# A change to a kernel

A Trainium2 kernel in raw Bass. Each change is traced through the code before it is run; then its result is given, and at the end why.

## The inputs

The reference program's inputs, by name, type and shape:

~~~text
x: float32 [4, 256, 256]
ctx_1024: float32 [4, 256, 128]
L0_xattn_in_proj_w: float32 [256, 128]
L0_xattn_conv_w: float32 [256, 1, 4]
L0_xattn_conv_b: float32 [256]
L0_xattn_x_proj_w: float32 [40, 256]
L0_xattn_dt_proj_w: float32 [256, 8]
L0_xattn_dt_proj_b: float32 [256]
L0_xattn_A_log: float32 [256, 16]
L0_xattn_D: float32 [256]
L0_ffn_router_w: float32 [64, 256]
L0_ffn_w_gate: float32 [64, 128, 256]
L0_ffn_w_up: float32 [64, 128, 256]
L0_ffn_w_down: float32 [64, 256, 128]
~~~

## The kernel

This version passes the check below. Parts that the changes do not touch are left out, as marked.

~~~python
from contextlib import ExitStack
import numpy as np
import concourse.bass as bass
from concourse import mybir
F32 = mybir.dt.float32
BF16 = mybir.dt.bfloat16
U32 = mybir.dt.uint32
U16 = mybir.dt.uint16
ALU = mybir.AluOpType
ACT = mybir.ActivationFunctionType
AX_X = mybir.AxisListType.X
P = 128
NB, L, DM, DI = 4, 256, 128, 256
H = 256
NS, KC, R = 16, 4, 8
E, TOPK, I = 64, 8, 128
C2 = DI // P
T = NB * L
NT = T // P
HN = NS // 2
STEPS = NB * C2 * 2
# ... lines 22 to 29 stand in the diff
SLOTS = E * CAP
OVER = SLOTS + E * T
KEY = 1 << 17
SPARE = T
WROW = 2 * C2 * I + H
# ... lines 35 to 37 left out
def consts():
    one = 0x3F80
    sel = np.zeros((96, 2 * NS, P), np.uint16)
# ... lines 41 to 44 left out
    tri = np.triu(ones, 1)
# ... lines 46 to 48 left out
    return {
        "c_sel": sel.reshape(96, -1),
        "c_tri": np.concatenate([tri, ones], 1),
        "c_ident": np.eye(P, dtype=np.float32),
        "c_place": np.ascontiguousarray(np.stack([over, base], 1).reshape(P, -1)),
    }
def program(nc, d, out):
    with ExitStack() as ctx:
        def sb(name, shape, dt=F32):
            return ctx.enter_context(nc.sbuf_tensor(name, shape, dt))
        def sem(name):
            return ctx.enter_context(nc.semaphore(name))
# ... lines 61 to 66 stand in the diff
        tri = sb("tri", [P, 2, P], BF16)
        ident = sb("ident", [P, P])
        place = sb("place", [P, 2, C2 * E])
        ctx_pad = sb("ctx_pad", [P, NB, L + KC - 1])
        in_proj = sb("in_proj", [P, C2, DM])
        vecs = sb("vecs", [P, C2, KC + 3 + NS])
        xp_w = sb("xp_w", [P, C2, 104])
        dt_w = sb("dt_w", [104, DI])
        rt_w = sb("rt_w", [P, C2, E])
        scaled = sb("scaled", [P, C2, KC, DM])
        conv_w = sb("conv_w", [P, C2, KC, P])
        a_exp = sb("a_exp", [P, C2, NS])
        a_neg = sb("a_neg", [P, C2, NS])
        x_sb = sb("x_sb", [P, NT, H])
        x2 = sb("x2", [P, NT, H])
        rows = sb("rows", [P, NT, ROW])
        hT = sb("hT", [P, C2, L])
        fill = sb("fill", [HALF, 2, ROW])
        u = sb("u", [P, NB, C2, L])
        bc = sb("bc", [96, NB, L], BF16)
        bc_rest = sb("bc_rest", [96, L])
        dt_low = sb("dt_low", [104, NB, L])
        dt_pos = sb("dt_pos", [P, C2, L])
        dt_abs = sb("dt_abs", [P, C2, L])
        dt_e = sb("dt_e", [P, C2, L])
        dt_ln = sb("dt_ln", [P, C2, L])
        dt_t = sb("dt_t", [P, C2, L])
        dt = sb("dt", [P, 2, C2, L])
        du = sb("du", [P, 2, C2, L])
# ... lines 96 to 100 left out
        mv = sb("mv", [P, NT, 2])
        var = sb("var", [P, NT, 1])
        rstd = sb("rstd", [P, NT, 1])
        newton = sb("newton", [P, NT, 1])
        nmr = sb("nmr", [P, NT, 1])
# ... lines 106 to 108 left out
        mv2 = sb("mv2", [P, C2, 2])
        rstd2 = sb("rstd2", [P, C2, 1])
        nmr2 = sb("nmr2", [P, C2, 1])
        var2 = sb("var2", [P, C2, 1])
        newton2 = sb("newton2", [P, C2, 1])
# ... lines 114 to 136 left out
        TH = T // 2
        hT_all = c_sb[:].rearrange("p a n l -> p (a n l)")[:, 0:C2 * T].rearrange("p (c t) -> p c t", c=C2)
        sg_all = c_sb[:].rearrange("p a n l -> p (a n l)")[:, C2 * T:C2 * T + T].rearrange("p (q t) -> p q t", q=2)
        mid_all = c_sb[:].rearrange("p a n l -> p (a n l)")[:, C2 * T + T:C2 * T + 2 * T].rearrange(
            "p (q t) -> p q t", q=2)
        w_tok = sb("w_tok", [P, 2, NT])
# ... lines 143 to 148 stand in the diff
        dve_seq = sem("dve_seq")
        scaled_ready, taps_ready, conv_w_ready = sem("scaled_ready"), sem("taps_ready"), sem("conv_w_ready")
        act_seq, a_ready, s_ident = sem("act_seq"), sem("a_ready"), sem("s_ident")
        xc_ready, u_ready = sem("xc_ready"), sem("u_ready")
        xdbl_ready, low_ready, bc_ready, dtv_ready = (
            sem(n) for n in ("xdbl_ready", "low_ready", "bc_ready", "dtv_ready"))
        act_soft, soft_used, soft_ready, pool_seq, dt_ready = (
            sem(n) for n in ("act_soft", "soft_used", "soft_ready", "pool_seq", "dt_ready"))
        dA_ready, scan_done = sem("dA_ready"), sem("scan_done")
        b_ready, b_used, c_ready, c_copied = sem("b_ready"), sem("b_used"), sem("c_ready"), sem("c_copied")
        hc_pool, hc_dve, y_added = sem("hc_pool"), sem("hc_dve"), sem("y_added")
        z_stats, gz_ready = sem("z_stats"), sem("gz_ready")
# ... lines 161 to 168 stand in the diff
        weights_ready = sem("weights_ready")
        sent = sem("sent")
        count_ready, flag_ready = sem("count_ready"), sem("flag_ready")
        w_loaded = [sem(f"w_loaded{i}") for i in range(RING)]
        xs_loaded = [sem(f"xs_loaded{i}") for i in range(RING)]
        added = [sem(f"added{i}") for i in range(RING)]
        xT_psum, xT_ready, gu_ready, sg_ready, mid_ready, y_ready, y_scaled, ws_ready = (
            sem(n) for n in ("xT_psum", "xT_ready", "gu_ready", "sg_ready", "mid_ready", "y_ready", "y_scaled", "ws_ready"))
        s_back, total_ready, s_out = [sem(f"s_back{i}") for i in range(2)], sem("total_ready"), sem("s_out")
        dn_w = [sem(f"dn_w{i}") for i in range(2)]
        dn_tp, dn_t, dn_wt, dn_g, dn_s, dn_m, dn_y, dn_acc = (
            sem(n) for n in ("dn_tp", "dn_t", "dn_wt", "dn_g", "dn_s", "dn_m", "dn_y", "dn_acc"))
        CB, DTB, DD, AL = KC, KC + 1, KC + 2, KC + 3
# ... lines 182 to 184 left out
        x_rows = d["x"].rearrange("b l h -> (b l) h").rearrange("(t p) h -> p t h", p=P)
        def step_of(s):
            return s // SPB, (s // 2) % C2, s % 2
        block = ctx.enter_context(nc.Block())
        @block.sync
        def _(sp):
            for name, tile in (("in_proj", in_proj), ("vecs", vecs)):
# ... lines 192 to 204 stand in the diff
                src = fill[:].rearrange("p j f -> p (j f)").unsqueeze(1).to_broadcast([HALF, n, 2 * ROW])
                sp.dma_start(slot_view[q * n:(q + 1) * n].rearrange("e p j f -> p e (j f)"),
                             src).then_inc(fill_done, 16)
            for s in range(2):
                sp.dma_start(sums[s].rearrange("(r p) h -> p r h", p=64),
                             fill[0:64, 0, 0:H].unsqueeze(1).to_broadcast([64, (T + CAP) // 64, H]),
                             ).then_inc(fill_done, 16)
            for i in range(RING):
                sp.dma_start(w_ring[:, i, :], expert_w[i]).then_inc(w_loaded[i], 16)
            sp.wait_ge(flag_ready, 1)
            overflow = sp.value_load(flag[0:1, 0:1], min_val=0, max_val=1)
            with sp.If(overflow):
                for i in range(RING):
                    sp.wait_ge(w_loaded[i], 16)
# ... lines 219 to 231 left out
            with sp.Else():
# ... lines 233 to 246 left out
                for i in range(RING):
                    sp.wait_ge(added[i], 32 * (E // RING))
                for q in range(2):
                    for s in range(2):
                        src = sums[s][q * (T // 2):(q + 1) * (T // 2), :].rearrange("(t p) h -> p t h", p=P)
                        sp.dma_start(back[q][:, s], src).then_inc(s_back[q], 16)
                for q in range(2):
                    sp.wait_ge(total_ready, q + 1)
                    sp.dma_start(out_rows[:, q * (NT // 2):(q + 1) * (NT // 2), :],
                                 x2[:, q * (NT // 2):(q + 1) * (NT // 2), :]).then_inc(s_out, 16)
                sp.wait_ge(s_out, 32)
        @block.tensor
# ... lines 259 to 277 stand in the diff
                mm.then_inc(xdbl_ready, 1)
            def prep_dt(b):
# ... lines 280 to 334 stand in the diff
                                          yg[:, c, lc * P:(lc + 1) * P], ident[:])
                mm.then_inc(yT_ready, 1)
            def turn_h(b):
                pe.wait_ge(h_ready, b + 1)
                for lc in range(C2):
                    for c in range(C2):
                        mm = pe.transpose(ps_post[:, c * L + lc * P:c * L + (lc + 1) * P],
                                          rows[:, 2 * b + lc, c * P:(c + 1) * P], ident[:])
# ... lines 343 to 348 stand in the diff
                                       hT[:, c, lc * P:(lc + 1) * P], rt_w[:, c, :],
                                       start=(c == 0), stop=(c == C2 - 1))
                mm.then_inc(logits_ready, 1)
            def ranks(b):
                pe.wait_ge(mask_ready, b + 1)
                strict, ones = tri[:, 0, :], tri[:, 1, :]
                for lc in range(C2):
                    o = ps_post[:, 256 + lc * E:256 + (lc + 1) * E]
                    pe.matmul(o, strict, mask[:, lc, :], start=True, stop=False)
                    mm = pe.matmul(o, ones, seen[:], start=False, stop=(lc == 0))
                    if lc:
                        mm = pe.matmul(o, ones, mask[:, 0, :], start=False, stop=True)
                mm.then_inc(rank_ready, 1)
            pe.wait_ge(scaled_ready, 2)
            pe.wait_ge(s_ident, 16)
            for c in range(C2):
                for k in range(KC):
                    mm = pe.transpose(ps[:, 6 + c, k * P:(k + 1) * P], scaled[:, c, k, :], ident[:])
# ... lines 367 to 403 stand in the diff
            ranks(NB - 1)
            pe.wait_ge(place_ready, NB)
            pe.matmul(ps_post[:, 0:E], tri[:, 1, :], seen[:], start=True, stop=True).then_inc(count_ready, 1)
            def turn(e, i, g):
# ... lines 408 to 410 left out
                for j in range(2):
                    for c in range(C2):
                        mm = pe.transpose(ps[:, i % 2, c * CAP + j * HALF:c * CAP + (j + 1) * HALF],
                                          xs[:, i, j, c * P:(c + 1) * P], ident[0:HALF, 0:HALF])
                mm.then_inc(xT_psum, 1)
            def gate_up(e, i, g):
# ... lines 417 to 420 left out
                for m in range(2):
                    for c in range(C2):
                        w = w_ring[:, i, (m * C2 + c) * I:(m * C2 + c + 1) * I]
                        mm = pe.matmul(ps[:, 2 + i % 2, m * 256:m * 256 + CAP], w, xT[:, i % 2, c, :],
                                       start=(c == 0), stop=(c == C2 - 1))
                mm.then_inc(gu_ready, 1)
            def down(e, i, g):
# ... lines 428 to 430 left out
                for j in range(2):
                    mm = pe.matmul(ps[0:HALF, 4 + i % 2, j * H:(j + 1) * H],
# ... lines 433 to 437 left out
            with pe.If(overflow):
                for t in range(NT):
                    if t >= 2:
                        pe.wait_ge(dn_t, t - 1)
                    for c in range(C2):
                        mm = pe.transpose(ps[:, t % 2, c * P:(c + 1) * P], rows[:, t, c * P:(c + 1) * P], ident[:])
                    mm.then_inc(dn_tp, 1)
                pe.wait_ge(dn_t, NT)
                def dense_expert(e, i, g):
                    pe.wait_ge(dn_w[i], 16 * (g + 1))
                    for q in range(2):
                        if not (isinstance(e, int) and e == 0):
                            pe.wait_ge(dn_m, 2 * e + q - 1)
                        for m in range(2):
                            for c in range(C2):
                                w = w_ring[:, i, (m * C2 + c) * I:(m * C2 + c + 1) * I]
                                mm = pe.matmul(ps[:, 2 * q + m, :], w, hT_all[:, c, q * TH:(q + 1) * TH],
                                               start=(c == 0), stop=(c == C2 - 1))
                        mm.then_inc(dn_g, 1)
                    for q in range(2):
# ... lines 458 to 460 left out
                        for t in range(NT // 2):
                            mm = pe.matmul(ps[:, 4 + 2 * q + t // 2, t % 2 * H:(t % 2 + 1) * H],
# ... lines 463 to 487 left out
        def _(act):
            def copy_c(b, n0, n1):
                for g in range(n0, n1):
                    if g == 0 and b >= 2:
                        act.wait_ge(hc_pool, SPB * (b - 1))
# ... lines 493 to 501 stand in the diff
                last.then_inc(u_ready, 1)
            def silu_z(b):
                if b == 0:
                    act.wait_ge(z_stats, 1)
                for c in range(C2):
                    t = 2 * b + c
                    last = act.activation(gz[:, b, c, :], x_sb[:, t, :], ACT.Silu, bias=nmr[:, t, :],
                                          scale=rstd[:, t, :])
                last.then_inc(gz_ready, 1)
            def prep_low(b):
                act.wait_ge(xdbl_ready, b + 1)
                act.activation(dt_low[96:96 + R, b, :], ps[96:96 + R, XDBL_BANK[b], 0:L],
                               ACT.Copy).then_inc(low_ready, 1)
            def prep_soft(b):
                act.wait_ge(dtv_ready, b + 1)
                if b >= 1:
                    act.wait_ge(dt_ready, 2 * b)
                src = ps[:, 0, :] if b == 0 else ps_prep
                for c in range(C2):
                    last = act.activation(dt_abs[:, c, :], src[:, c * L:(c + 1) * L], ACT.Abs,
                                          bias=vecs[:, c, DTB:DTB + 1])
                last.then_inc(act_soft, 1)
                for c in range(C2):
                    last = act.activation(dt_pos[:, c, :], src[:, c * L:(c + 1) * L], ACT.Relu,
                                          bias=vecs[:, c, DTB:DTB + 1])
                last.then_inc(soft_used, 1)
                act.wait_ge(act_soft, 2 * b + 1)
# ... lines 529 to 535 stand in the diff
                    act.wait_ge(edges, 1)
# ... lines 537 to 610 stand in the diff
                if not (isinstance(e, int) and e < 2):
                    act.wait_ge(mid_ready, e - 1)
                act.activation(sg[:, i % 2, :], ps[:, 2 + i % 2, 0:CAP], ACT.Silu).then_inc(sg_ready, 1)
            def scale_y(e, i, g):
# ... lines 615 to 618 left out
                for j in range(2):
                    last = act.activation(y_sb[:, i, j, :], ps[0:HALF, 4 + i % 2, j * H:(j + 1) * H],
                                          ACT.Copy, scale=w_slot[:, i, j:j + 1])
                last.then_inc(y_scaled, 1)
# ... lines 623 to 645 left out
        @block.gpsimd
        def _(pool):
            pool.iota(fill[:, :, ROW - 1].bitcast(U32), [[1, 2]], base=SPARE, channel_multiplier=2).then_inc(fill_made, 1)
# ... lines 649 to 659 stand in the diff
                pool.wait_ge(dt_ready, 2 * b + 1)
                pool.tensor_tensor(du[:, b % 2], dt[:, b % 2], u[:, b], ALU.mult).then_inc(dt_ready, 1)
            def times_c(s):
                b, c, h = step_of(s)
                pool.wait_ge(scan_done, s + 1)
                pool.wait_ge(c_copied, b * HN + (h + 1) * HN // 2)
                n = pool_states(s)
                a = hs[:, s % 2, HN - n:HN, :]
                pool.tensor_tensor(a, a, c_sb[:, b % 2, (h + 1) * HN - n:(h + 1) * HN, :],
                                   ALU.mult).then_inc(hc_pool, 1)
            def send(b, lo, hi):
                if lo == 0:
                    pool.wait_ge(place_ready, b + 1)
                    pool.wait_ge(weights_ready, b + 1)
                    if b == 0:
                        pool.wait_ge(fill_done, 16 * 6)
                        pool.wait_ge(id_made, 2)
                for k in range(lo, hi):
                    t = 2 * b + k // TOPK
                    pool.indirect_dma_start(
# ... lines 680 to 697 stand in the diff
            def add_rows(e, i, g):
                pool.wait_ge(y_scaled, e + 1)
                if i >= 2:
                    pool.wait_ge(added[i - 2], 32 * (g + 1))
                elif not (isinstance(g, int) and g == 0):
# ... lines 703 to 705 left out
                pool.tensor_tensor(tick[:, 1:2], tick[:, 0:1], tick[:, 0:1], ALU.add).then_inc(ticked, 1)
                for j in range(2):
                    pool.indirect_dma_start(
                        sums[i % 2], bass.IndirectOffsetOnAxis(xs[:, i, j, ROW - 1:ROW].bitcast(U32), 0),
                        y_sb[:, i, j, :], None, compute_op=ALU.add).then_inc(added[i], 16)
            overflow = pool.value_load(flag[0:1, 0:1], min_val=0, max_val=1)
            with pool.If(overflow):
                pool.wait_ge(sent, 16 * NT * TOPK)
# ... lines 714 to 720 left out
        def _(dve):
            seq = [0]
            def link(ins):
                ins.then_inc(dve_seq, 1)
                seq[0] += 1
                dve.wait_ge(dve_seq, seq[0])
            def one_plus(b):
# ... lines 728 to 734 stand in the diff
                src = ps[0:96, XDBL_BANK[b], 0:L]
                link(dve.tensor_copy(s, src))
                link(dve.tensor_tensor(bc_rest[:], src, s, ALU.subtract))
                dve.tensor_copy(s[32:64], bc_rest[32:64])
                link(dve.tensor_copy(s[64:96], bc_rest[64:96]))
                dve.tensor_tensor(s[64:96], bc_rest[64:96], s[64:96], ALU.subtract).then_inc(bc_ready, 1)
            def stats(src, st, mv, var):
                for c in range(src.shape[1]):
                    ins = dve.bn_stats(st[:, c, :], src[:, c, :])
                link(ins)
                for c in range(src.shape[1]):
                    ins = dve.bn_aggr(mv[:, c, :], st[:, c, :])
                link(ins)
                return dve.tensor_scalar(var[:], mv[:, :, 1:2], LN_EPS, None, ALU.add)
            def scales(mv, var, rstd, newton, nmr):
                link(dve.tensor_tensor(newton[:], rstd[:], rstd[:], ALU.mult))
                link(dve.tensor_tensor(newton[:], newton[:], var[:], ALU.mult))
# ... lines 752 to 758 stand in the diff
                    dve.wait_ge(b_ready, 2 * s + q + 1)
                    ins = dve.tensor_tensor(
# ... lines 761 to 766 stand in the diff
                    dve.wait_ge(y_added, s - 1)
                dve.tensor_tensor_scan(
                    hs[:, s % 2].rearrange("p n l -> p (n l)"), dA[:, s % 2].rearrange("p n l -> p (n l)"),
                    dBu[:].rearrange("p n l -> p (n l)"), 0.0, ALU.mult, ALU.add).then_inc(scan_done, 1)
            def times_c(s):
                b, c, h = step_of(s)
                dve.wait_ge(scan_done, s + 1)
                dve.wait_ge(c_copied, b * HN + (h + 1) * HN // 2)
                n = pool_states(s)
                a = hs[:, s % 2, 0:HN - n, :]
                dve.tensor_tensor(a, a, c_sb[:, b % 2, h * HN:(h + 1) * HN - n, :],
                                  ALU.mult).then_inc(hc_dve, 1)
            def gated(b):
                dve.wait_ge(y_added, SPB * (b + 1))
                for c in range(C2):
                    ins = dve.scalar_tensor_tensor(yg[:, c, :], u[:, b, c, :], vecs[:, c, DD:DD + 1],
                                                   ps_y[:, c * L:(c + 1) * L], ALU.mult, ALU.add)
                link(ins)
                dve.wait_ge(gz_ready, b + 1)
                dve.tensor_tensor(yg[:], yg[:], gz[:, b], ALU.mult).then_inc(yg_ready, 1)
            def residual(b):
                dve.wait_ge(yT_ready, b + 1)
# ... lines 789 to 800 stand in the diff
                    dve.wait_ge(ex_ready, b)
                dve.tensor_reduce(neg_max[:], ps_post[:, 0:C2 * E].rearrange("p (t e) -> p t e", e=E), AX_X,
                                  ALU.max, negate=True).then_inc(max_ready, 1)
            def choose(b):
                dve.wait_ge(ex_ready, b + 1)
                for t in range(C2):
                    ins = dve.max(top[:, t, :], ex[:, t, :])
                link(ins)
                for t in range(C2):
                    ins = dve.match_replace(rest[:, t, :], top[:, t, :], ex[:, t, :], -1.0)
                link(ins)
                if b >= 1:
                    dve.wait_ge(rank_ready, b)
                dve.tensor_scalar(mask[:], rest[:], 0.0, None, ALU.is_lt).then_inc(mask_ready, 1)
                link(dve.reciprocal(inv_sum[:], ex_sum[:]))
                dve.wait_ge(mask_ready, b + 1)
                for t in range(C2):
                    ins = dve.scalar_tensor_tensor(rows[:, 2 * b + t, H:H + E], ex[:, t, :], inv_sum[:, t:t + 1],
                                                   mask[:, t, :], ALU.mult, ALU.mult)
                ins.then_inc(weights_ready, 1)
            def places(b):
# ... lines 822 to 834 left out
                dve.tensor_scalar(slot_of[:, 2 * b:2 * b + 2, :], key_top[:], -1.0, float(KEY), ALU.mult,
                                  ALU.add).then_inc(place_ready, 1)
            dve.memset(fill[:, :, 0:ROW - 1], 0.0).then_inc(fill_made, 1)
            dve.memset(dA[:, :, :, 0:1], 0.0).then_inc(edges, 1)
            link(dve.memset(seen[:], 0.0))
            dve.wait_ge(s_small, 32)
            for c in range(C2):
                for k in range(KC):
                    ins = dve.tensor_scalar(scaled[:, c, k, :], in_proj[:, c, :], vecs[:, c, k:k + 1], None,
                                            ALU.mult)
# ... lines 845 to 878 stand in the diff
            dve.wait_ge(count_ready, 1)
            link(dve.tensor_reduce(count[:], ps_post[:, 0:E], AX_X, ALU.max))
            dve.tensor_scalar(flag[:], count[:], float(CAP), None, ALU.is_gt).then_inc(flag_ready, 1)
            def copy_rows(e, i, g):
# ... lines 883 to 885 left out
                dve.tensor_copy(xT[:, i % 2], ps[:, i % 2, 0:C2 * CAP].rearrange("p (c s) -> p c s", c=C2)
                                ).then_inc(xT_ready, 1)
                col = xs[:, i, :, bass.ds(H + e, 1)].rearrange("p j o -> p (j o)")
# ... lines 889 to 899 left out
            with dve.If(overflow):
# ... lines 901 to 904 left out
                def dense_sums(e, i):
# ... lines 906 to 916 left out
                    for q in range(2):
# ... lines 918 to 920 left out
                        for t in range(NT // 2):
                            tile = x2[:, q * NT // 2 + t, :]
                            k = q * NT // 2 + t
                            ins = dve.scalar_tensor_tensor(
# ... lines 925 to 954 left out
    bc = xp[:, R:]
# ... lines 956 to 983 left out
~~~

## The check

Each version is built for the chip and then run in the instruction-level simulator with its race detector on. The run must end, and the outputs must be finite and agree with the reference within bounds. A version can fail by a data race, a semaphore race, a deadlock, NaN or inf, wrong values, a read of memory that it has not written, or a refusal by the build. The simulator fills memory that was never written with NaN and refuses most reads of bytes that still belong to an earlier tile.

## Change 1, to the kernel above

~~~diff
--- before.py
+++ after.py
@@ -22,8 +22,8 @@
 SPB = C2 * 2
 LN_EPS = 1e-5
 C_GROUPS = (0, 1, 3, 6, NS // 2)
-CONV_BANK = (4, 5, 2, 3)
-XDBL_BANK = (6, 7, 5, 6)
+CONV_BANK = (4, 7, 6, 5)
+XDBL_BANK = (6, 7, 6, 5)
 CAP = 192
 HALF = CAP // 2
 ROW = H + E + 1
@@ -61,6 +61,8 @@
         ps = ctx.enter_context(nc.psum_tensor("ps", [P, 8, 512], F32))
         ps_b = [ps[:, 2 * q:2 * q + 2, :].rearrange("p a f -> p (a f)") for q in range(2)]
         ps_c, ps_y, ps_prep, ps_post = (ps[:, k, :] for k in (4, 5, 6, 7))
+        def c_bank(b, g):
+            return ps_prep if b >= 1 and g % 2 else ps_c
         slots = nc.dram_tensor("slots", (OVER, ROW), F32, kind="Internal").ap()
         sums = [nc.dram_tensor(f"sums{q}", (T + CAP, H), F32, kind="Internal").ap() for q in range(2)]
         sel = sb("sel", [96, 2 * NS, P], BF16)
@@ -143,6 +145,7 @@
         back = [dA[:, q].rearrange("p n l -> p (n l)").rearrange("p (s t h) -> p s t h", s=2, h=H)
                 for q in range(2)]
         s_ctx, s_small, s_const, s_x = (sem(n) for n in ("s_ctx", "s_small", "s_const", "s_x"))
+        s_router = sem("s_router")
         fill_made, fill_done = sem("fill_made"), sem("fill_done")
         id_made = sem("id_made")
         edges = sem("edges")
@@ -161,8 +164,8 @@
         e1_ready = sem("e1_ready")
         z_var, z_root, x2_var, x2_root = (
             sem(n) for n in ("z_var", "z_root", "x2_var", "x2_root"))
-        yg_ready, yT_ready, x2_stats, h_ready, hT_psum, hT_ready, logits_ready = (
-            sem(n) for n in ("yg_ready", "yT_ready", "x2_stats", "h_ready", "hT_psum", "hT_ready", "logits_ready"))
+        yg_ready, yT_ready, h_ready, hT_psum, hT_ready, logits_ready = (
+            sem(n) for n in ("yg_ready", "yT_ready", "h_ready", "hT_psum", "hT_ready", "logits_ready"))
         max_ready, ex_ready, mask_ready, rank_ready, rank_used, place_ready = (
             sem(n) for n in ("max_ready", "ex_ready", "mask_ready", "rank_ready", "rank_used", "place_ready"))
         ticked = sem("ticked")
@@ -192,13 +195,13 @@
                 sp.dma_start(tile[:], d[name]).then_inc(s_small, 16)
             sp.dma_start(ctx_pad[:], d["ctxT"]).then_inc(s_ctx, 16)
             sp.dma_start(ident[:], d["c_ident"]).then_inc(s_ident, 16)
-            sp.dma_start(x_sb[:], x_rows).then_inc(s_x, 16)
             sp.dma_start(xp_w[:], d["xp_w"]).then_inc(s_const, 16)
             sp.dma_start(dt_w[96:104, :], d["dt_wT"]).then_inc(s_const, 16)
             sp.dma_start(sel[:].bitcast(U16), d["c_sel"].rearrange("k (j m) -> k j m", m=P)).then_inc(s_const, 16)
-            sp.dma_start(rt_w[:], d["rt_w"]).then_inc(s_const, 16)
-            sp.dma_start(tri[:].bitcast(U16), d["c_tri"].rearrange("p (a m) -> p a m", a=2)).then_inc(s_const, 16)
-            sp.dma_start(place[:], d["c_place"].rearrange("p (a m) -> p a m", a=2)).then_inc(s_const, 16)
+            sp.dma_start(x_sb[:], x_rows).then_inc(s_x, 16)
+            sp.dma_start(rt_w[:], d["rt_w"]).then_inc(s_router, 16)
+            sp.dma_start(tri[:].bitcast(U16), d["c_tri"].rearrange("p (a m) -> p a m", a=2)).then_inc(s_router, 16)
+            sp.dma_start(place[:], d["c_place"].rearrange("p (a m) -> p a m", a=2)).then_inc(s_router, 16)
             sp.wait_ge(fill_made, 2)
             for q in range(4):
                 n = E // 4
@@ -259,19 +262,18 @@
         def _(pe):
             def bank_of(b):
                 return ps[:, CONV_BANK[b], :]
-            def prep_x(b):
-                for c in range(C2):
-                    for k in range(KC):
-                        mm = pe.matmul(bank_of(b)[:, c * L:(c + 1) * L], conv_w[:, c, k, :],
-                                       ctx_pad[:, b, k:k + L], start=(k == 0), stop=(k == KC - 1))
+            def prep_x(b, c):
+                if b == 2 and c == 0:
+                    pe.wait_ge(bc_ready, 1)
+                    pe.wait_ge(low_ready, 1)
+                for k in range(KC):
+                    mm = pe.matmul(bank_of(b)[:, c * L:(c + 1) * L], conv_w[:, c, k, :],
+                                   ctx_pad[:, b, k:k + L], start=(k == 0), stop=(k == KC - 1))
                 mm.then_inc(xc_ready, 1)
             def prep_bc(b):
                 pe.wait_ge(u_ready, b + 1)
                 if b == 0:
-                    pe.wait_ge(s_const, 16 * 6)
-                if b == 3:
-                    pe.wait_ge(bc_ready, 1)
-                    pe.wait_ge(low_ready, 1)
+                    pe.wait_ge(s_const, 16 * 3)
                 o = ps[0:104, XDBL_BANK[b], 0:L]
                 for c in range(C2):
                     mm = pe.matmul(o, xp_w[:, c, :], u[:, b, c, :], start=(c == 0), stop=(c == C2 - 1))
@@ -280,55 +282,61 @@
                 if b == 0:
                     pe.wait_ge(low_ready, 1)
                 elif b == 1:
-                    pe.wait_ge(low_ready, NB)
-                    pe.wait_ge(bc_ready, NB)
+                    pe.wait_ge(low_ready, 3)
+                    pe.wait_ge(bc_ready, 3)
+                else:
+                    pe.wait_ge(c_copied, b * HN)
                 o = ps[:, 0, :] if b == 0 else ps_prep
                 for c in range(C2):
                     mm = pe.matmul(o[:, c * L:(c + 1) * L], dt_w[96:96 + R, c * P:(c + 1) * P],
                                    dt_low[96:96 + R, b, :], start=True, stop=True)
                 mm.then_inc(dtv_ready, 1)
-            def spread_b(s):
+            def spread_b(s, q):
                 b, c, h = step_of(s)
                 pe.wait_ge(bc_ready, b + 1)
-                for q in range(2):
-                    if s >= 1:
-                        pe.wait_ge(b_used, 2 * (s - 1) + q + 1)
-                    elif q == 0:
-                        pe.wait_ge(soft_used, 1)
-                    else:
-                        pe.wait_ge(u_ready, NB)
-                    for k in range(4):
-                        mm = pe.matmul(ps_b[q][:, k * L:(k + 1) * L], sel[:, h * HN + 4 * q + k, :],
-                                       bc[:, b, :], start=True, stop=True)
-                    mm.then_inc(b_ready, 1)
+                if s >= 1:
+                    pe.wait_ge(b_used, 2 * (s - 1) + q + 1)
+                elif q == 0:
+                    pe.wait_ge(soft_used, 1)
+                for k in range(4):
+                    mm = pe.matmul(ps_b[q][:, k * L:(k + 1) * L], sel[:, h * HN + 4 * q + k, :],
+                                   bc[:, b, :], start=True, stop=True)
+                mm.then_inc(b_ready, 1)
             def spread_c(b, n0, n1):
                 for g in range(n0, n1):
-                    if b * HN + g >= 1:
-                        pe.wait_ge(c_copied, b * HN + g)
+                    pe.wait_ge(bc_ready, b + 1)
+                    if b == 0 and g >= 1:
+                        pe.wait_ge(c_copied, g)
+                    elif b >= 1:
+                        pe.wait_ge(c_copied, b * HN + max(g - 1, 0))
+                        if g == 1:
+                            pe.wait_ge(soft_used, b + 1)
                     for k in range(2):
-                        mm = pe.matmul(ps_c[:, k * L:(k + 1) * L], sel[:, NS + 2 * g + k, :],
+                        mm = pe.matmul(c_bank(b, g)[:, k * L:(k + 1) * L], sel[:, NS + 2 * g + k, :],
                                        bc[:, b, :], start=True, stop=True)
                     mm.then_inc(c_ready, 1)
-            def add_states(s):
+            def add_states(s, half):
                 b, c, h = step_of(s)
-                if s == 0:
-                    pe.wait_ge(bc_ready, 3)
-                    pe.wait_ge(low_ready, 3)
-                if c == 0 and h == 0 and b >= 1:
-                    pe.wait_ge(yg_ready, b)
-                pe.wait_ge(hc_pool, s + 1)
-                pe.wait_ge(hc_dve, s + 1)
-                for n in range(HN):
+                if half == 0:
+                    if s == 0:
+                        pe.wait_ge(bc_ready, 4)
+                        pe.wait_ge(low_ready, 4)
+                    if c == 0 and h == 0 and b >= 1:
+                        pe.wait_ge(yg_ready, b)
+                    pe.wait_ge(hc_pool, s + 1)
+                    pe.wait_ge(hc_dve, s + 1)
+                for n in range(half * HN // 2, (half + 1) * HN // 2):
                     mm = pe.matmul(ps_y[:, c * L:(c + 1) * L], ident[:], hs[:, s % 2, n, :],
                                    start=(h == 0 and n == 0), stop=(h == 1 and n == HN - 1))
-                mm.then_inc(y_added, 1)
+                if half == 1:
+                    mm.then_inc(y_added, 1)
             def turn_y(b):
                 pe.wait_ge(yg_ready, b + 1)
                 if b >= 1:
                     pe.wait_ge(rank_used, b)
                 else:
-                    pe.wait_ge(low_ready, NB)
-                    pe.wait_ge(bc_ready, NB)
+                    pe.wait_ge(low_ready, 2)
+                    pe.wait_ge(bc_ready, 2)
                 for c in range(C2):
                     for lc in range(C2):
                         mm = pe.transpose(ps_post[:, lc * H + c * P:lc * H + (c + 1) * P],
@@ -343,6 +351,8 @@
                 mm.then_inc(hT_psum, 1)
             def router(b):
                 pe.wait_ge(hT_ready, b + 1)
+                if b == 0:
+                    pe.wait_ge(s_router, 16 * 3)
                 for lc in range(C2):
                     for c in range(C2):
                         mm = pe.matmul(ps_post[:, lc * E:(lc + 1) * E],
@@ -367,37 +377,45 @@
                 mm.then_inc(taps_ready, 1)
             pe.wait_ge(conv_w_ready, 2)
             pe.wait_ge(s_ctx, 16)
-            prep_x(0)
-            prep_x(1)
+            for c in range(C2):
+                prep_x(0, c)
             prep_bc(0)
-            prep_x(2)
-            prep_x(3)
             prep_dt(0)
+            spread_b(0, 0)
+            spread_b(0, 1)
+            pe.wait_ge(u_ready, 1)
+            for b in range(1, NB):
+                for c in range(C2):
+                    spread_c(0, 2 * b + c - 2, 2 * b + c - 1)
+                    prep_x(b, c)
+            spread_c(0, 6, 8)
             for b in range(1, NB):
                 prep_bc(b)
-            spread_b(0)
-            pe.wait_ge(u_ready, 1)
-            spread_c(0, 0, HN)
             for s in range(STEPS):
                 b, c, h = step_of(s)
                 k = s % SPB
+                if b >= 1 and k == 1:
+                    turn_y(b - 1)
+                if b >= 1 and k == 2:
+                    turn_h(b - 1)
+                if s >= 1:
+                    add_states(s - 1, 0)
                 if s + 1 < STEPS:
-                    spread_b(s + 1)
+                    spread_b(s + 1, 0)
+                if s >= 1:
+                    add_states(s - 1, 1)
+                if s + 1 < STEPS:
+                    spread_b(s + 1, 1)
                 if k == 0 and b + 1 < NB:
                     prep_dt(b + 1)
+                if b >= 1 and k == 2:
+                    router(b - 1)
+                if b >= 1 and k == 3:
+                    ranks(b - 1)
                 if b + 1 < NB:
-                    spread_c(b + 1, C_GROUPS[k], C_GROUPS[k] + 1 if k else 0)
-                if b >= 1 and k == 1:
-                    turn_h(b - 1)
-                if b >= 1 and k == 2:
-                    ranks(b - 1)
-                add_states(s)
-                if b >= 1 and k == 0:
-                    turn_y(b - 1)
-                if b >= 1 and k == 1:
-                    router(b - 1)
-                if b + 1 < NB:
-                    spread_c(b + 1, C_GROUPS[k] + 1 if k else 0, C_GROUPS[k + 1])
+                    spread_c(b + 1, C_GROUPS[k], C_GROUPS[k + 1])
+            for half in range(2):
+                add_states(STEPS - 1, half)
             turn_y(NB - 1)
             turn_h(NB - 1)
             router(NB - 1)
@@ -493,9 +511,9 @@
                         act.wait_ge(hc_dve, SPB * (b - 1))
                     act.wait_ge(c_ready, b * HN + g + 1)
                     act.activation(c_sb[:, b % 2, 2 * g:2 * g + 2, :].rearrange("p n l -> p (n l)"),
-                                   ps_c, ACT.Copy).then_inc(c_copied, 1)
+                                   c_bank(b, g), ACT.Copy).then_inc(c_copied, 1)
             def silu_u(b):
-                act.wait_ge(xc_ready, b + 1)
+                act.wait_ge(xc_ready, C2 * (b + 1))
                 for c in range(C2):
                     last = act.activation(u[:, b, c, :], ps[:, CONV_BANK[b], c * L:(c + 1) * L], ACT.Silu,
                                           bias=vecs[:, c, CB:CB + 1])
@@ -529,7 +547,7 @@
                 act.activation(dt_e[:], dt_abs[:], ACT.Exp, scale=-1.0).then_inc(act_soft, 1)
                 act.wait_ge(act_soft, 2 * b + 2)
                 act.activation(dt_ln[:], dt_e[:], ACT.Ln, bias=1.0).then_inc(soft_ready, 1)
-            def decay(s):
+            def decay(s, n0=0, n1=HN):
                 b, c, h = step_of(s)
                 act.wait_ge(dt_ready, 2 * b + 1)
                 if s == 0:
@@ -537,74 +555,65 @@
                     act.wait_ge(a_ready, 1)
                 if s >= 2:
                     act.wait_ge(scan_done, s - 1)
-                for n in range(HN):
+                for n in range(n0, n1):
                     last = act.activation(dA[:, s % 2, n, 1:L], dt[:, b % 2, c, 1:L], ACT.Exp,
                                           scale=a_neg[:, c, h * HN + n:h * HN + n + 1])
-                last.then_inc(dA_ready, 1)
+                if n1 == HN:
+                    last.then_inc(dA_ready, 1)
             def root(var, rstd, ready, done, b):
                 act.wait_ge(ready, b + 1)
                 act.activation(rstd[:], var[:], ACT.Ln).then_inc(done, 1)
                 act.wait_ge(done, 2 * b + 1)
                 act.activation(rstd[:], rstd[:], ACT.Exp, scale=-0.5).then_inc(done, 1)
-            def norm_h(b):
-                act.wait_ge(x2_stats, b + 1)
-                for lc in range(C2):
-                    last = act.activation(rows[:, 2 * b + lc, 0:H], x2[:, 2 * b + lc, :], ACT.Identity,
-                                          bias=nmr2[:, lc, :], scale=rstd2[:, lc, :])
-                last.then_inc(h_ready, 1)
-                act.wait_ge(hT_psum, b + 1)
-                act.activation(hT[:], ps_post.rearrange("p (c l) -> p c l", c=C2),
-                               ACT.Copy).then_inc(hT_ready, 1)
             def exp_router(b):
                 act.wait_ge(max_ready, b + 1)
                 for lc in range(C2):
                     last = act.activation(ex[:, lc, :], ps_post[:, lc * E:(lc + 1) * E], ACT.Exp,
                                           bias=neg_max[:, lc:lc + 1], accum_out=ex_sum[:, lc:lc + 1])
                 last.then_inc(ex_ready, 1)
+            act.preload_act_table_set("silu_and_others")
+            for c in range(C2):
+                act.wait_ge(taps_ready, c + 1)
+                act.activation(conv_w[:, c].rearrange("p k m -> p (k m)"), ps[:, 6 + c, :],
+                               ACT.Copy).then_inc(conv_w_ready, 1)
+            silu_u(0)
+            prep_low(0)
             act.preload_act_table_set("natural_log_exp_and_others")
             act.wait_ge(s_small, 32)
             act.activation(a_exp[:], vecs[:, :, AL:AL + NS], ACT.Exp).then_inc(act_seq, 1)
             act.wait_ge(act_seq, 1)
             act.activation(a_neg[:], a_exp[:], ACT.Copy, scale=-1.0).then_inc(a_ready, 1)
-            for c in range(C2):
-                act.wait_ge(taps_ready, c + 1)
-                act.activation(conv_w[:, c].rearrange("p k m -> p (k m)"), ps[:, 6 + c, :],
-                               ACT.Copy).then_inc(conv_w_ready, 1)
+            prep_soft(0)
+            copy_c(0, 0, 1)
+            decay(0)
+            copy_c(0, 1, 4)
             root(var, rstd, z_var, z_root, 0)
+            decay(1, 0, HN // 2)
+            copy_c(0, 4, 6)
+            decay(1, HN // 2, HN)
+            copy_c(0, 6, 8)
             act.preload_act_table_set("silu_and_others")
-            silu_u(0)
-            prep_low(0)
             for b in range(1, NB):
                 silu_u(b)
+            for b in range(1, NB):
+                prep_low(b)
             for b in range(NB):
                 silu_z(b)
             act.preload_act_table_set("natural_log_exp_and_others")
-            prep_soft(0)
-            for b in range(1, NB):
-                prep_low(b)
-            copy_c(0, 0, 2)
-            decay(0)
-            copy_c(0, 2, HN)
             for s in range(STEPS):
                 b, c, h = step_of(s)
                 k = s % SPB
-                if s + 1 < STEPS and k < 3:
+                if b >= 1 and k == 3:
+                    exp_router(b - 1)
+                if 1 <= s < STEPS - 1:
                     decay(s + 1)
-                if b + 1 < NB:
-                    copy_c(b + 1, C_GROUPS[k], C_GROUPS[k] + 1 if k else 0)
+                if b >= 1 and k == 1:
+                    root(var2, rstd2, x2_var, x2_root, b - 1)
                 if k == 0 and b + 1 < NB:
                     prep_soft(b + 1)
-                if b >= 1 and k == 0:
-                    root(var2, rstd2, x2_var, x2_root, b - 1)
-                if b >= 1 and k == 1:
-                    norm_h(b - 1)
-                    exp_router(b - 1)
                 if b + 1 < NB:
-                    copy_c(b + 1, C_GROUPS[k] + 1 if k else 0, C_GROUPS[k + 1])
-                if s + 1 < STEPS and k == 3:
-                    decay(s + 1)
+                    copy_c(b + 1, C_GROUPS[k], C_GROUPS[k + 1])
             root(var2, rstd2, x2_var, x2_root, NB - 1)
-            norm_h(NB - 1)
             exp_router(NB - 1)
             def silu_gate(e, i, g):
                 act.wait_ge(gu_ready, e + 1)
@@ -649,11 +658,11 @@
             pool.iota(rows[:, :, ROW - 1].bitcast(U32), [[P, NT]], base=0, channel_multiplier=1).then_inc(id_made, 1)
             def soft(b):
                 pool.wait_ge(soft_ready, b + 1)
-                pool.wait_ge(e1_ready, b + 1)
+                pool.wait_ge(e1_ready, b)
                 pool.tensor_tensor(dt_t[:], dt_e[:], dt_t[:], ALU.subtract).then_inc(pool_seq, 1)
-                pool.wait_ge(pool_seq, 2 * b + 1)
+                pool.wait_ge(pool_seq, 2 * b - 1)
                 pool.tensor_tensor(dt_t[:], dt_ln[:], dt_t[:], ALU.add).then_inc(pool_seq, 1)
-                pool.wait_ge(pool_seq, 2 * b + 2)
+                pool.wait_ge(pool_seq, 2 * b)
                 if b >= 2:
                     pool.wait_ge(scan_done, SPB * (b - 1))
                 pool.tensor_tensor(dt[:, b % 2], dt_pos[:], dt_t[:], ALU.add).then_inc(dt_ready, 1)
@@ -680,18 +689,15 @@
                         slots, bass.IndirectOffsetOnAxis(slot_of[:, t, k % TOPK:k % TOPK + 1], 0),
                         rows[:, t, :], None).then_inc(sent, 16)
             pool.memset(tick[:], 0.0).then_inc(id_made, 1)
-            soft(0)
             for s in range(STEPS):
                 b, c, h = step_of(s)
                 k = s % SPB
                 times_c(s)
                 if k == 0 and b + 1 < NB:
                     soft(b + 1)
-                if k == 3 and b >= 1:
-                    send(b - 1, 0, 4)
-                if k < 3 and b >= 2:
-                    send(b - 2, 4 * k + 4, 4 * k + 8)
-            send(NB - 2, 4, 2 * TOPK)
+                if b >= 2:
+                    send(b - 2, 4 * k, 4 * k + 4)
+            send(NB - 2, 0, 2 * TOPK)
             send(NB - 1, 0, 2 * TOPK)
             pool.wait_ge(sent, 16 * NT * TOPK)
             pool.wait_ge(flag_ready, 1)
@@ -728,7 +734,15 @@
                 dve.wait_ge(act_soft, 2 * b + 2)
                 if b >= 1:
                     dve.wait_ge(dt_ready, 2 * b)
-                dve.tensor_scalar(dt_t[:], dt_e[:], 1.0, -1.0, ALU.add, ALU.add).then_inc(e1_ready, 1)
+                return dve.tensor_scalar(dt_t[:], dt_e[:], 1.0, -1.0, ALU.add, ALU.add)
+            def first_soft():
+                link(one_plus(0))
+                link(dve.tensor_tensor(dt_t[:], dt_e[:], dt_t[:], ALU.subtract))
+                dve.wait_ge(soft_ready, 1)
+                link(dve.tensor_tensor(dt_t[:], dt_ln[:], dt_t[:], ALU.add))
+                dve.tensor_tensor(dt[:, 0], dt_pos[:], dt_t[:], ALU.add).then_inc(dt_ready, 1)
+                dve.wait_ge(dt_ready, 1)
+                dve.tensor_tensor(du[:, 0], dt[:, 0], u[:, 0], ALU.mult).then_inc(dt_ready, 1)
             def prep_parts(b):
                 dve.wait_ge(xdbl_ready, b + 1)
                 s = bc[:, b, :]
@@ -752,7 +766,7 @@
                 link(dve.tensor_scalar(newton[:], newton[:], -0.5, 1.5, ALU.mult, ALU.add))
                 link(dve.tensor_tensor(rstd[:], rstd[:], newton[:], ALU.mult))
                 return dve.scalar_tensor_tensor(nmr[:], mv[:, :, 0:1], -1.0, rstd[:], ALU.mult, ALU.mult)
-            def scan_step(s):
+            def step_inputs(s):
                 b, c, h = step_of(s)
                 dve.wait_ge(dt_ready, 2 * b + 2)
                 for q in range(2):
@@ -761,6 +775,7 @@
                         dBu[:, 4 * q:4 * q + 4, :], ps_b[q].rearrange("p (n l) -> p n l", n=4),
                         du[:, b % 2, c, :].unsqueeze(1).to_broadcast([P, 4, L]), ALU.mult)
                     ins.then_inc(b_used, 1)
+            def scan_step(s):
                 dve.wait_ge(b_used, 2 * s + 2)
                 dve.wait_ge(dA_ready, s + 1)
                 if s >= 2:
@@ -789,12 +804,17 @@
                 tiles = x2[:, 2 * b:2 * b + 2, :]
                 link(dve.tensor_tensor(tiles, ps_post.rearrange("p (t h) -> p t h", h=H),
                                        x_sb[:, 2 * b:2 * b + 2, :], ALU.add))
-                if b >= 1:
-                    dve.wait_ge(h_ready, b)
                 stats(tiles, st2, mv2, var2).then_inc(x2_var, 1)
-            def residual_scales(b):
+            def norm_h(b):
                 dve.wait_ge(x2_root, 2 * b + 2)
-                scales(mv2, var2, rstd2, newton2, nmr2).then_inc(x2_stats, 1)
+                link(scales(mv2, var2, rstd2, newton2, nmr2))
+                for lc in range(C2):
+                    last = dve.tensor_scalar(rows[:, 2 * b + lc, 0:H], x2[:, 2 * b + lc, :], rstd2[:, lc, :],
+                                             nmr2[:, lc, :], ALU.mult, ALU.add)
+                last.then_inc(h_ready, 1)
+            def copy_hT(b):
+                dve.wait_ge(hT_psum, b + 1)
+                dve.tensor_copy(hT[:], ps_post.rearrange("p (c l) -> p c l", c=C2)).then_inc(hT_ready, 1)
             def router_max(b):
                 dve.wait_ge(logits_ready, b + 1)
                 if b >= 1:
@@ -845,34 +865,40 @@
                 ins.then_inc(scaled_ready, 1)
             dve.wait_ge(s_x, 16)
             stats(x_sb[:], st, mv, var).then_inc(z_var, 1)
-            dve.wait_ge(z_root, 2)
-            scales(mv, var, rstd, newton, nmr).then_inc(z_stats, 1)
             prep_parts(0)
-            one_plus(0)
-            for b in range(1, NB):
-                prep_parts(b)
+            first_soft()
             for s in range(STEPS):
                 b, c, h = step_of(s)
                 k = s % SPB
+                step_inputs(s)
+                if b >= 1 and k == 1:
+                    residual(b - 1)
+                if b >= 1 and k == 2:
+                    copy_hT(b - 1)
+                if b >= 1 and k == 3:
+                    choose(b - 1)
+                if k == 1 and b + 1 < NB:
+                    one_plus(b + 1).then_inc(e1_ready, 1)
+                if s == 0:
+                    dve.wait_ge(z_root, 2)
+                    scales(mv, var, rstd, newton, nmr).then_inc(z_stats, 1)
                 scan_step(s)
+                times_c(s)
+                if s == 0:
+                    for later in range(1, NB):
+                        prep_parts(later)
                 if b >= 1 and k == 0:
                     gated(b - 1)
                 if b >= 1 and k == 1:
-                    residual_scales(b - 1)
+                    norm_h(b - 1)
                 if b >= 1 and k == 2:
-                    choose(b - 1)
-                times_c(s)
-                if k == 0 and b + 1 < NB:
-                    one_plus(b + 1)
-                if b >= 1 and k == 0:
-                    residual(b - 1)
-                if b >= 1 and k == 1:
                     router_max(b - 1)
-                if b >= 1 and k == 2:
+                if b >= 1 and k == 3:
                     places(b - 1)
             gated(NB - 1)
             residual(NB - 1)
-            residual_scales(NB - 1)
+            norm_h(NB - 1)
+            copy_hT(NB - 1)
             router_max(NB - 1)
             choose(NB - 1)
             places(NB - 1)
~~~

### Trace

1. The hunks, in order.
 - CONV_BANK becomes (4,7,6,5) and XDBL_BANK (6,7,6,5).
 - `c_bank` puts odd C groups of b>=1 in `ps_prep` (bank 6), the rest in `ps_c` (bank 4).
 - `s_router` is new and `x2_stats` goes. The sync queue moves `x_sb` later and splits the constants 3 + 3.
 - PE: `prep_x` goes per c; `spread_b` and `add_states` go by halves; waits and the main order are redone.
 - ACT: start order, split `decay`, `norm_h` removed, main loop reordered.
 - Pool: `soft(0)` removed, `pool_seq` and `e1_ready` counts shifted, `send` rescheduled.
 - DVE: `first_soft`, `step_inputs`, `norm_h`, `copy_hT` and a new loop order.

2. Constants. `s_const` is now raised by xp_w, dt_w and sel: 48, and `prep_bc(0)` waits 16*3. `s_router` is raised by rt_w, tri and place: 48. Does anything read them early? rt_w is read in `router`, tri in `ranks`, both on PE after `pe.wait_ge(s_router, 16 * 3)` at b==0. The printed part of `places` does not show its read of place; a read behind `rank_ready` would inherit PE's wait. The deciding line there is left out.

3. ACT start. `silu_u(0)` now reads `vecs` before `act.wait_ge(s_small, 32)`. Is that unordered with the DMA? ACT first waits `taps_ready`, which PE raises after `scaled_ready` 2, which DVE raises after `dve.wait_ge(s_small, 32)`. The chain orders it.

4. Banks at the start. Taps sit in 6 and 7 and are copied by `conv_w_ready` 2.
 - conv 0 takes bank 4, and `u_ready` 1 precedes `spread_c(0,0,1)` into bank 4.
 - xdbl 0 takes bank 6; `prep_x(2,0)` into 6 waits `bc_ready` 1 and `low_ready` 1.
 - conv 1 takes 7 and conv 3 takes 5, which nothing still reads.
 - `prep_bc(1..3)` write 7, 6, 5 after `u_ready` 2, 3, 4, when the conv data there has been read.
 - `spread_b(0,1)` lost its `u_ready` wait, but banks 2 and 3 no longer hold conv data, so there is no reader to wait for.
 - `spread_b(0,0)` keeps `soft_used` 1 for bank 0.
 ACT and DVE both read an xdbl bank, on partitions 96..103 and 0..95. The Trainium skill's PSUM page puts collisions at bank × quadrant, and these are different quadrants.

5. Counts. `xc_ready` rises twice per b and `silu_u` waits `C2 * (b + 1)`: 2, 4, 6, 8, matching.

6. Does the start deadlock? ACT does silu_u(0), prep_low(0), prep_soft(0), then copy_c(0,0,1). PE needs `bc_ready` 1 from DVE `prep_parts(0)`, which waits only `xdbl_ready` 1 after the x statistics. `decay(0)` needs `dt_ready` 1 from `first_soft`, which needs `act_soft` 2 and `soft_ready` 1, both raised earlier on ACT. copy_c(0,1,4) is fed by PE between the prep_x calls. `root` needs `z_var`; DVE at s=0 then gets `z_root` 2. `times_c(0)` needs `c_copied` 4, raised before root. `silu_z` needs `z_stats`, raised at s=0 before the scan. `prep_parts(1..3)` need `xdbl_ready` 2..4, fed by ACT silu_u(1..3). No cycle.

7. `first_soft`. Each dt_t step goes through `link`, and `dve.wait_ge(dt_ready, 1)` precedes the du product. Its read of u[:,0] follows `soft_ready` from ACT, which wrote u earlier. Two engines now raise `dt_ready`; can a wait meet the wrong one? Pool's first raise (to 3) follows `e1_ready` 1, which DVE raises in `one_plus(1)` after `dt_ready` 2. The increments are totally ordered.

8. Pool counts. soft(1) raises `pool_seq` to 1 and 2 and waits 2b-1=1 and 2b=2; soft(3) waits 5 and 6. `e1_ready` b matches one raise per b from 1. soft(2) overwrites dt[0] after `scan_done` 4, when decays and inputs of steps 0..3 are finished.

9. `one_plus(1)` now comes at s=1. Pool blocks in soft(1) after times_c(0). DVE reaches it after step_inputs(1) (`b_ready` 3, 4 from PE s=0) and needs `act_soft` 4. ACT's prep_soft(1) needs PE prep_dt(1), which needs `low_ready` 3 and `bc_ready` 3; DVE raised the latter at the end of s=0. Nothing there needs Pool's times_c(1). At s=9, residual(1) precedes one_plus(3): it needs turn_y(1), gated(1) at s=8, y_added 8 and `hc_pool` 8 from Pool's s=7. That also runs.

10. C groups for b=1. g=0 (bank 4) waits `c_copied` 8. g=1 (bank 6) waits 8 and `soft_used` 2, after prep_soft(1) has read bank 6. g=2 waits 9, so group 0 has left bank 4; g=3 waits 10, so group 1 has left bank 6; g=7 waits 14. prep_dt(2) into bank 6 waits 16. Middle trip b=2: g=1 waits 16 and `soft_used` 3. ACT follows the same C_GROUPS slices, so each copy has its producer.

11. Does single-buffered dBu survive the split? step_inputs(s+1) follows scan_step(s) on DVE, and times_c(s) in between waits `scan_done` s+1. scan_step(s) waits `b_used` 2s+2. hs is reused after `y_added` s-1. decay(s+1) at ACT trip s waits `scan_done` s, so dA's slot is free; decay(1)'s two halves raise `dA_ready` once, at n1==HN.

12. PE halves. add_states(s-1) comes at trip s; half 0 holds the hc waits and half 1 raises `y_added`. add_states(0) waits `bc_ready` 4 and `low_ready` 4 before writing bank 5 (xdbl 3). At s=5 turn_y(0) waits `yg_ready` 1; gated(0) at DVE s=4 waits `y_added` 4 from PE s=4. spread_b(6,q) waits 11 and 12, raised by step_inputs(5).

13. Post chain for b=0, bank 7. turn_y(0) at s=5 waits `low_ready` 2 and `bc_ready` 2 (xdbl 1). DVE residual(0) follows, ACT root at s=5, norm_h(0) at the end of s=5, turn_h(0) at PE s=6, copy_hT(0), router(0), router_max(0), exp_router(0) at ACT s=7, choose(0), ranks(0), places(0). Each link is a semaphore. ranks writes bank 7 only after `mask_ready`, which follows `ex_ready`; turn_y(1) waits `rank_used` 1.

14. The removed wait on `h_ready` in residual guarded mv2, rstd2 and nmr2 against ACT's old norm_h. Those readers are now on DVE. Could ACT's next root overwrite rstd2 too soon? It waits `x2_var`, raised after DVE waited `hT_psum`, which follows `h_ready`. Ordered. norm_h's scalars are linked fp32 [P,1] operands in a `tensor_scalar`; copy_hT is a PSUM read by VectorE into SBUF. Both are legal.

15. `send`: s=8..11 sends b=0 slices 0..16, s=12..15 sends b=1, then b=2 and b=3 in full; 64 in all equals NT*TOPK. The lo==0 waits come first each time. DVE's, ACT's and PE's tails after step 15 pair up: root, norm_h, turn_h, copy_hT, router, max, exp, choose, ranks, places.

16. No fault follows from the printed lines. The riskiest new access is PE writing odd C groups into bank 6 while ACT also uses it for dt; `pe.wait_ge(soft_used, b + 1)` and `pe.wait_ge(c_copied, b * HN)` close it. The forecast is that the version should pass; the remaining doubt lies in the left-out lines.

Verdict before the run: it passes the check (chance of passing: 88 in 100).

### Result

The version passed the check.

## Why change 1 passed

A near version failed with a data race:

~~~text
PsumBankConflict: PSUM bank conflict (core 0): Activation READ(ps) and the earlier PE WRITE(ps) both use PSUM bank 4, partitions 0-31, and nothing orders them: the earlier instruction is PE instruction #16 and engine Activation is only synchronized with PE instructions through #12.
Prior Instruction I-318 :  PE Matmult out=[dt.float32@ps_set+2304:[[4096, 128], [1, 256]]] in=[dt.float32@ctx_pad_set+3:[[1036, 128], [1, 256]], dt.float32@conv_w_set+896:[[1024, 128], [1, 128]]] start_tensor_calc=False stop_tensor_calc=True tile_size=(128, 128) tile_position=(0, 0)  update:S[xc_ready]++1
[cut]
~~~

From that version to this one:

~~~diff
--- before.py
+++ after.py
@@ -514,6 +514,6 @@
                                    c_bank(b, g), ACT.Copy).then_inc(c_copied, 1)
             def silu_u(b):
+                act.wait_ge(xc_ready, C2 * (b + 1))
                 for c in range(C2):
-                    act.wait_ge(xc_ready, C2 * b + c + 1)
                     last = act.activation(u[:, b, c, :], ps[:, CONV_BANK[b], c * L:(c + 1) * L], ACT.Silu,
                                           bias=vecs[:, c, CB:CB + 1])
~~~

The easiest place to break is the split of `prep_x` by `c`. Both halves of one batch lie in one bank: `bank_of(b)[:, c * L:(c + 1) * L]`, with `L` = 256 in a 512-column bank. `xc_ready` now rises after each half, so ACT could start on half 0 while PE still fills half 1. `act.wait_ge(xc_ready, C2 * (b + 1))` prevents this by holding ACT until both halves are written.

The near version waited `C2 * b + c + 1` inside the loop, so batch 0's first read waited for 1. Its message names the pair. Offset 2304 is 4*512 + 256, which is half 1 of bank 4. PE instruction #16 is the last of 8 transposes, 4 matmuls of half 0 and 4 of half 1; ACT was synchronized only through #12, the end of half 0. The columns differ, but the rule is by bank: the Trainium skill's PSUM page says engines sharing a bank and quadrant collide even at different addresses. In the kernel before the change, one increment after both halves gave the same protection.

The later batches' halves also share a bank, but ACT reads them only after waiting for `c_ready` 8 in `copy_c(0, 6, 8)`, which PE raises after the last `prep_x`.

On a chip. No chip run of this version is shown, and a pass in the simulator leaves that open.

The trace in hindsight. The forecast was right. One detail of step 14 is false: it lists mv2 among what the removed `h_ready` wait guarded against ACT's old norm_h, but the removed lines show that norm_h read x2, nmr2 and rstd2 and not mv2, and the printed code reads mv2 only on DVE. The step's conclusion still holds. The deciding place is step 5, which checks only the counts 2, 4, 6, 8 and never asks whether ACT may read one half of a bank while PE writes the other. Step 16 names bank 6 as the riskiest access, while the near version failed in bank 4. Step 2 left the read of `place` to unprinted lines, and step 6 argued the start order by hand; the pass settles both for the simulator.

To carry over. When a producer's semaphore is split into finer increments, check whether the pieces share a PSUM bank and quadrant. If they do, and the producer does not wait for the consumer's read before it writes the next piece, a consumer on another engine must still wait for the last piece, even though it reads other columns.
